# PSUM placement of the group-norm scratch (mean, reciprocal root, deviations) and the tensor engine's wait before each statistics product

A Trainium2 kernel in raw Bass, reviewed for correctness before it was run.

## The reference

~~~python
import numpy as np
import jax
import jax.numpy as jnp
def _softmax(x, axis=-1):
    return jax.nn.softmax(x, axis=axis)
def _gelu(x):
    return jax.nn.gelu(x, approximate=True)
def _silu(x):
    return jax.nn.silu(x)
def _sigmoid(x):
    return jax.nn.sigmoid(x)
def _layernorm(x, axis=-1, eps=1e-05):
    m = jnp.mean(x, axis=axis, keepdims=True)
    v = jnp.var(x, axis=axis, keepdims=True)
    return (x - m) / jnp.sqrt(v + eps)
def _scatter_add(tgt, idx, src, axis=0):
    return tgt.at[idx].add(src)
def _segment_sum(src, seg, n):
    return jax.ops.segment_sum(src, seg, n)
kernel_name = 'mk_conv_preact_d2_conv_nchw192_r2_73b36b'
def setup_inputs(seed: int=0):
    np.random.seed(seed)
    _w = jnp.asarray
    def _rec_inputs():
        import jax
        import jax.numpy as jnp
        _gk = jax.random.key(seed)
        x = -0.0001836 + 1 * jax.random.normal(jax.random.fold_in(_gk, 1), (4, 96, 128, 128), jnp.float32)
        return x
    x = _rec_inputs()
    def _L0_conv_setup():
        import jax, jax.numpy as jnp
        import numpy as np
        B, C, H, W = (8, 96, 128, 128)
        def _dwconv(x, w, pad):
            return jax.lax.conv_general_dilated(x, w, window_strides=(1, 1), padding=[(pad, pad), (pad, pad)], dimension_numbers=('NCHW', 'OIHW', 'NCHW'), feature_group_count=x.shape[1])
        key = jax.random.key(seed)
        k1, k2, k3, k4, k5 = jax.random.split(key, 5)
        x = jax.random.normal(k1, (B, C, H, W), dtype=jnp.float32)
        w1 = jax.random.normal(k2, (C, 1, 1, 1), dtype=jnp.float32) * 0.1
        w3 = jax.random.normal(k3, (C, 1, 3, 3), dtype=jnp.float32) * 0.1
        w5 = jax.random.normal(k4, (C, 1, 5, 5), dtype=jnp.float32) * 0.1
        alpha = jax.random.normal(k5, (4,), dtype=jnp.float32)
        return {'x': x, 'w1': w1, 'w3': w3, 'w5': w5, 'alpha': alpha}
    _L0_conv_all = _L0_conv_setup()
    _L0_conv_in = {k: v for k, v in _L0_conv_all.items() if k in ('w1', 'w3', 'w5', 'alpha')}
    del _L0_conv_all
    def _L1_conv_setup():
        import jax, jax.numpy as jnp
        import numpy as np
        from jax import lax
        key = jax.random.key(seed)
        k1, k2, k3 = jax.random.split(key, 3)
        B, C, H, W = (16, 96, 64, 64)
        x = jax.random.normal(k1, (B, C, H, W), dtype=jnp.float32)
        fan_in = 9.0
        bound = 1.0 / np.sqrt(fan_in)
        w = jax.random.uniform(k2, (1, 1, 3, 3), jnp.float32, -bound, bound)
        b = jax.random.uniform(k3, (1,), jnp.float32, -bound, bound)
        return {'x': x, 'w': w, 'b': b}
    _L1_conv_all = _L1_conv_setup()
    _L1_conv_in = {k: v for k, v in _L1_conv_all.items() if k in ('w', 'b')}
    del _L1_conv_all
    return {'x': x, 'L0_conv_w1': _L0_conv_in['w1'], 'L0_conv_w3': _L0_conv_in['w3'], 'L0_conv_w5': _L0_conv_in['w5'], 'L0_conv_alpha': _L0_conv_in['alpha'], 'L1_conv_w': _L1_conv_in['w'], 'L1_conv_b': _L1_conv_in['b']}
def reference(x, L0_conv_w1, L0_conv_w3, L0_conv_w5, L0_conv_alpha, L1_conv_w, L1_conv_b):
    import jax
    import jax.numpy as jnp
    def _L0_conv_ref(x, w1, w3, w5, alpha):
        import jax, jax.numpy as jnp
        import numpy as np
        B, C, H, W = (8, 96, 128, 128)
        def _dwconv(x, w, pad):
            return jax.lax.conv_general_dilated(x, w, window_strides=(1, 1), padding=[(pad, pad), (pad, pad)], dimension_numbers=('NCHW', 'OIHW', 'NCHW'), feature_group_count=x.shape[1])
        out1 = _dwconv(x, w1, 0)
        out3 = _dwconv(x, w3, 1)
        out5 = _dwconv(x, w5, 2)
        return alpha[0] * x + alpha[1] * out1 + alpha[2] * out3 + alpha[3] * out5
    def _L1_conv_ref(x, w, b):
        import jax, jax.numpy as jnp
        import numpy as np
        from jax import lax
        B, C, H, W = x.shape
        xr = x.reshape(B * C, 1, H, W)
        y = lax.conv_general_dilated(xr, w, window_strides=(1, 1), padding=((1, 1), (1, 1)), dimension_numbers=('NCHW', 'OIHW', 'NCHW'))
        y = y + b[None, :, None, None]
        return y.reshape(B, C, H, W)
    def _gn(v, G=32, eps=1e-05):
        B_, C_, H_, W_ = v.shape
        g = v.reshape(B_, G, C_ // G, H_, W_)
        m = jnp.mean(g, axis=(2, 3, 4), keepdims=True)
        s = jnp.var(g, axis=(2, 3, 4), keepdims=True)
        return ((g - m) / jnp.sqrt(s + eps)).reshape(v.shape)
    def _ln_c(v, eps=1e-06):
        m = jnp.mean(v, axis=1, keepdims=True)
        s = jnp.var(v, axis=1, keepdims=True)
        return (v - m) / jnp.sqrt(s + eps)
    def _ln_t(v, eps=1e-05):
        m = jnp.mean(v, axis=-1, keepdims=True)
        s = jnp.var(v, axis=-1, keepdims=True)
        return (v - m) / jnp.sqrt(s + eps)
    def _to_tokens(v):
        B_, C_, H_, W_ = v.shape
        return v.reshape(B_, C_, H_ * W_).transpose(0, 2, 1)
    def _from_tokens(t, like):
        B_, C_, H_, W_ = like.shape
        return t.transpose(0, 2, 1).reshape(B_, C_, H_, W_)
    x = x + _L0_conv_ref(_gn(x), L0_conv_w1, L0_conv_w3, L0_conv_w5, L0_conv_alpha)
    x = x + _L1_conv_ref(_gn(x), L1_conv_w, L1_conv_b)
    return x
_drawn_inputs = setup_inputs
def setup_inputs(seed=0):
    import zlib
    import numpy as np
    out = dict(_drawn_inputs(seed))
    spreads = {}
    factors = {}
    for name, (base, spread) in spreads.items():
        noise = np.random.default_rng([zlib.crc32(name.encode()), seed]).standard_normal(out[name].shape)
        drawn = base * np.exp(spread * noise) if base else spread * noise
        out[name] = jnp.asarray(drawn.astype(out[name].dtype))
    for name, factor in factors.items():
        out[name] = (out[name] * factor).astype(out[name].dtype)
    return out
~~~

## The kernel before

This version failed with a data race:

~~~text
PsumBankConflict: PSUM bank conflict (core 0): DVE WRITE(ps_h) and the earlier PE WRITE(ps_h) both use PSUM bank 6, partitions 0-31, and nothing orders them: the earlier instruction is PE instruction #24 and engine DVE is only synchronized with PE instructions through #15. Two engines may not access one 2048-byte PSUM bank within the same 32-partition quadrant at the same time, reads included and whether or not their bytes overlap (here partitions 0-63 on PE and 0-127 on DVE): the bank is one single-ported RAM per partition and the hardware does not arbitrate. On trn2 the NEFF runs to completion and NRT reports TRAINIUM_NC_ERROR_TYPE_PSUM_COLLISION (NRT_EXEC_COMPLETED_WITH_ERR, code 1004), a colliding read can return corrupted data and a colliding Activation or DVE write is mostly dropped; measured for every pairing of a PE write, an Activation read or write and a DVE read or write in one block, clean across quadrants and across banks. Order the two with a semaphore wait, or put them on different banks. (neuron-cc's scheduler fences such pairs, in a pass concourse does not run; Tile serializes the accesses to each PSUM bank.)
Prior Instruction I-748 :  PE Matmult out=[dt.float32@ps_h_set+368:[[512, 64], [1, 1]]] in=[dt.bfloat16@identb_set+96:[[97, 97], [1, 1]], dt.bfloat16@k_unscale_set:[[64, 97], [1, 64]]] start_tensor_calc=True stop_tensor_calc=True tile_size=(128, 64) tile_position=(0, 0)  update:S[halo_w_made]++1
[cut]
~~~

Parts that the change does not touch are left out, as marked.

~~~python
import concourse.bass as bass
from concourse import mybir
from contextlib import ExitStack
def preact_conv_stack(nc: bass.Bass, x: bass.AP, w1: bass.AP, w3: bass.AP, w5: bass.AP, alpha: bass.AP,
                      w_b: bass.AP, b_b: bass.AP, out: bass.AP):
    fp32 = mybir.dt.float32
    fp16 = mybir.dt.float16
    bf16 = mybir.dt.bfloat16
    i32 = mybir.dt.int32
    ALU = mybir.AluOpType
    ACT = mybir.ActivationFunctionType
    AX = mybir.AxisListType
    NB, C, H, W = x.shape
    GROUPS = 32
    CG = C // GROUPS
    NU = GROUPS // 2
    P = H
    R = H // 2
    K5 = 5
    PAD = K5 // 2
    WP = W + 2 * PAD
    NM = 2 * K5
    TOEP = 2 * R - 1
    NK = C + 1
    GN_EPS = 1e-5
    SUB = CG * W
    ROW = NB * CG * WP
    EDGE = ROW - 2 * PAD
    HX, HY, HBIAS = 60, 18, 32
    HROWS = (HX, HBIAS + 3)
    FAR = (2, 1)
    TAPS = (range(K5), range(1, K5 - 1))
    NX = 4
    NQ = NU + 3
    NF = 2
    WIN = 8
    RUN = (R + R // WIN - 1) * NM
    G_SCALE = 256.0
    W_SCALE = 2.0 ** 14
    ONE = 2.0 ** 15
    NCROSS = 3
    X, Y = 0, 1
    LO, HI = slice(0, R), slice(R, P)
    HALVES = (LO, HI)
    ctx = ExitStack()
    with ctx:
        def sb(name, shape, dt=fp32):
            return ctx.enter_context(nc.sbuf_tensor(name, shape, dt))
        def sem(name):
            return ctx.enter_context(nc.semaphore(name))
        diag_dram = nc.dram_tensor("diag_scratch", [NK, WIN, RUN], fp16, kind="Internal").ap()
        edge_dram = [nc.dram_tensor(f"edge_scratch{s}", [2, 2, 2, 2, FAR[s], ROW], fp16, kind="Internal").ap() for s in (X, Y)]
        k_w1 = sb("k_w1", [NK, 1])
        k_w3 = sb("k_w3", [NK, 3, 3])
        k_w5 = sb("k_w5", [NK, K5, K5])
        k_alpha = sb("k_alpha", [NK, 4])
        k_b = sb("k_b", [NK, 1])
        kern = sb("kern", [NK, K5, K5])
        k_mid = sb("k_mid", [NK, 1])
        k_max = sb("k_max", [NK, 1])
        k_min = sb("k_min", [NK, 1])
        k_abs = sb("k_abs", [NK, 1])
        k_pow = sb("k_pow", [NK, 1])
        k_inv = sb("k_inv", [NK, 1])
        k_bias = sb("k_bias", [NK, 3])
        k_rest2 = sb("k_rest2", [NK, 2])
        k_unscale = sb("k_unscale", [NK, R], bf16)
        diag = sb("diag", [NK, TOEP, NM], fp16)
        ident = sb("ident", [NK, NK], fp16)
        identb = sb("identb", [NK, NK], bf16)
        pick_x = sb("pick_x", [NK, 4, R], fp16)
        pick_y = sb("pick_y", [NK, 3, R], fp16)
        unscale = sb("unscale", [P, NU * CG + 1])
        ones_mean = sb("ones_mean", [P, R])
        ones_var = sb("ones_var", [P, R])
        eps_t = sb("eps_t", [P, 1])
        warm = sb("warm", [P, 1])
        halo_w = [sb("halo_wX", [P, NU * CG, 2, R], fp16), sb("halo_wY", [P, 2, R], fp16)]
        band3 = sb("band3", [P, R * NM], fp16)
        band5 = sb("band5", [P, 2, CG, R * NM], fp16)
        xt = sb("xt", [P, NX, NB, 2, CG, 2, W])
        gn_f = sb("gn_f", [P, 2 * NF, CG, 2, W])
        gn = [sb(f"gn{s}", [P, 2, 2, 2, NB, CG, WP], fp16) for s in "XY"]
        gn_hi = [t[:, :, 0, :, :, :, :] for t in gn]
        gn_lo = [t[:, :, 1, :, :, :, :] for t in gn]
        halo = [sb(f"halo{s}", [P, 2, NB, CG, WP], fp16) for s in "XY"]
        cross = sb("cross", [P, NCROSS, NB, W])
        stats = sb("stats", [P, 2, 2, NB, 2, 6])
        var = sb("var", [P, 2 * NB])
        std = sb("std", [P, 2 * NB])
        newton = sb("newton", [P, 2 * NB])
        g_mul = sb("g_mul", [P, 2, 2 * NB])
        g_add = sb("g_add", [P, 2, 2 * NB])
        ps = ctx.enter_context(nc.psum_tensor("ps", [P, CG, 2, 4 * W], fp32))
        ps_h = ctx.enter_context(nc.psum_tensor("ps_h", [P, 4 * W], fp32))
        mean = ps_h[:, 384:384 + 2 * NB]
        r0 = ps_h[:, 400:400 + 2 * NB]
        dev = ps_h[:, 416:416 + 8 * NB]
        ps_s = ctx.enter_context(nc.psum_tensor("ps_s", [P, 4 * W], fp32))
        k_in = sem("k_in")
        k_rest = sem("k_rest")
        diag_zero = sem("diag_zero")
        ident_ready = sem("ident_ready")
        picks_zero = sem("picks_zero")
        halo_w_zero = sem("halo_w_zero")
        halo_ones = sem("halo_ones")
        k_step = sem("k_step")
        picks_ready = sem("picks_ready")
        halo_w_made = sem("halo_w_made")
        halo_w_ready = sem("halo_w_ready")
        k_first_out = sem("k_first_out")
        k_last_out = sem("k_last_out")
        k_out = sem("k_out")
        const_ready = sem("const_ready")
        pads_zero = sem("pads_zero")
        band3_in = sem("band3_in")
        x_first_in = [sem(f"x_first_in{b}") for b in range(NB)]
        x_unit_in = [sem(f"x_unit_in{n}") for n in range(1, 4)]
        x_in = [sem(f"x_in{r}") for r in range(NX)]
        band_in = [sem(f"band_in{p}") for p in range(2)]
        stored = [sem(f"stored{r}") for r in range(NX)]
        edges_landed = [sem(f"edges_landed{s}") for s in "XY"]
        halo_in = [[sem(f"halo_in{s}{p}") for p in range(2)] for s in "XY"]
        conv_done = [sem("conv1_done"), sem("conv2_done")]
        evac_done = [sem("evac1_done"), sem("evac2_done")]
        cross_out = sem("cross_out")
        cross_added = sem("cross_added")
        stats_done = sem("stats_done")
        mean_done = sem("mean_done")
        dev_done = sem("dev_done")
        var_done = sem("var_done")
        std_done = sem("std_done")
        norm_step = sem("norm_step")
        affine_ready = sem("affine_ready")
        hi_done = [sem(f"hi_done{s}") for s in "XY"]
        f_done = [sem(f"f_done{s}") for s in "XY"]
        lo_split_done = [sem(f"lo_split_done{s}") for s in "XY"]
        lo_done = [sem(f"lo_done{s}") for s in "XY"]
        NORM_OPS = 8
        WARM_UP = 11
        LAST = NU - 1
        LAG = 2
        PERIODS = NU + LAG
        block = ctx.enter_context(nc.Block())
        def first_channel(i, g):
            return 4 * CG * (i // 2) + 2 * CG * g + CG * (i % 2)
        def x_of(i):
            return xt[:, (i // 2) % NX, :, i % 2, :, :, :]
        def q_of(s, i):
            if s == Y:
                return i + 3
            return i if i < 3 else i + 1
        def unit_of(s, n):
            i = n - 3 if s == Y else n if n < 3 else n - 1
            return i if 0 <= i < NU and q_of(s, i) == n else None
        def f_slot(s, i, b):
            if split(s, i):
                return (NF * s + b) % (2 * NF)
            return NF * s + (NB * i + b) % NF
        def crossed(i, c):
            return c < NCROSS if i < LAST else c >= CG - 2
        def crossed_to(i):
            return sum(crossed(n, c) for n in range(i + 1) for c in range(CG))
        def halo_landed(n):
            return 64 * (n // 2 + 1)
        def split(s, i):
            return (s, i) in ((X, 0), (Y, LAST))
        def edges_out(eng, s, i):
            p = i % 2
            pitch = gn[s][0:1, 0, 0, 0, 0, 0, :].ap[0][0]
            eng.wait_ge(lo_done[s], NB * (i + 1))
            if split(s, i):
                eng.wait_ge(lo_split_done[s], 2)
            eng.wait_ge(hi_done[s], NB * (i + 1))
            for side in range(2):
                if s == X:
                    for g in range(2):
                        row = R * g + (0, R - 2)[side]
                        src = gn[s][row:row + 2, p, :, 1 - side, :, :, :].rearrange("r h b c w -> r h (b c w)")
                        eng.dma_start(edge_dram[s][p, g, :, side, :, :].rearrange("h r e -> r h e"), src).then_inc(edges_landed[s], 16)
                else:
                    row = (0, R - 1)[side]
                    src = gn[s][row:row + 1, p, :, 1 - side, :, :, :]
                    eng.dma_start(edge_dram[s][p, :, :, side, 0, :],
                                  bass.AP(src.tensor, src.offset, [[R * pitch, 2], [2 * ROW, 2], [1, ROW]]))\
                       .then_inc(edges_landed[s], 16)
        def edges_in(eng, s, i):
            p = i % 2
            taps = TAPS[s]
            rows = 2 * FAR[s]
            n = rows * len(taps)
            eng.wait_ge(edges_landed[s], (64, 32)[s] * (i + 1))
            if i >= 2:
                eng.wait_ge(conv_done[s], 4 * CG * (i - 1))
            for g in range(2):
                src = edge_dram[s][p, g, 0, 0, 0:1, :]
                for at, parts in ((0, 2), (2, 1)):
                    eng.dma_start(halo[s][R * g + at * n:R * g + (at + parts) * n, p, :, :, :]
                                  .rearrange("r b c w -> r (b c w)")[:, 0:EDGE],
                                  bass.AP(src.tensor, src.offset + taps[0], [[ROW, parts * rows], [1, len(taps)], [1, EDGE]]))\
                       .then_inc(halo_in[s][p], 16)
        def load_unit(eng, n, b, done):
            for g in range(2):
                c = first_channel(n, g)
                eng.dma_start(xt[HALVES[g], (n // 2) % NX, b, n % 2, :, :, :].rearrange("p c e w -> p (c e) w"),
                              x[b, c:c + CG, :, :].rearrange("c (e p) w -> p (c e) w", e=2)).then_inc(done, 16)
        def load_pair(eng, m, b):
            for g in range(2):
                c = first_channel(2 * m, g)
                eng.dma_start(xt[HALVES[g], m % NX, b, :, :, :, :].rearrange("p u c e w -> p (u c e) w"),
                              x[b, c:c + 2 * CG, :, :].rearrange("c (e p) w -> p (c e) w", e=2)).then_inc(x_in[m % NX], 16)
        def store_unit(eng, n, b):
            for g in range(2):
                c = first_channel(n, g)
                eng.dma_start(out[b, c:c + CG, :, :].rearrange("c (e p) w -> p (c e) w", e=2),
                              xt[HALVES[g], (n // 2) % NX, b, n % 2, :, :, :].rearrange("p c e w -> p (c e) w"))\
                   .then_inc(stored[(n // 2) % NX], 16)
        def store_pair(eng, m, b):
            for g in range(2):
                c = first_channel(2 * m, g)
                eng.dma_start(out[b, c:c + 2 * CG, :, :].rearrange("c (e p) w -> p (c e) w", e=2),
                              xt[HALVES[g], m % NX, b, :, :, :, :].rearrange("p u c e w -> p (u c e) w"))\
                   .then_inc(stored[m % NX], 16)
        @block.sync
        def _(sp):
            with nc.allow_non_contiguous_dma(reason="a few small weights"):
                sp.dma_start(k_w5[0:C, :, :], w5.rearrange("c a h w -> c (a h) w")).then_inc(k_in, 16)
                sp.dma_start(k_w1[0:C, :], w1.rearrange("c a h w -> c (a h w)")).then_inc(k_in, 16)
                sp.dma_start(k_w3[C:NK, :, :], w_b.rearrange("c a h w -> c (a h) w")).then_inc(k_in, 16)
                sp.dma_start(k_b[C:NK, :], b_b.rearrange("(a n) -> a n", a=1)).then_inc(k_in, 16)
            for b in range(2, NB):
                load_unit(sp, 0, b, x_first_in[b])
            def save_runs(rows, to, done):
                src = diag[rows, R - R // WIN:R, :]
                dst = diag_dram[to:to + 1, :, :]
                n = rows.stop - rows.start
                sp.dma_start(bass.AP(dst.tensor, dst.offset, [[2 * WIN * RUN, n], [RUN, WIN], [1, RUN]]),
                             bass.AP(src.tensor, src.offset, [[src.ap[0][0], n], [-(R // WIN) * NM, WIN], [1, RUN]]))\
                  .then_inc(done, 16)
            def save_pair(m, done):
                for g in range(2):
                    k = first_channel(2 * m, g)
                    save_runs(slice(k, k + 2 * CG), 4 * CG * m + g, done)
            def load_band(i):
                m = i // 2
                sp.wait_ge(k_out if m else k_first_out, 32 * max(m, 1))
                if i >= 2:
                    sp.wait_ge(conv_done[X], 4 * CG * (i - 1))
                for c in range(CG):
                    k = 4 * CG * m + 2 * (CG * (i % 2) + c)
                    win = diag_dram[k:k + 1, :, :]
                    sp.dma_start(band5[:, i % 2, c, :],
                                 bass.AP(win.tensor, win.offset + (R // WIN - 1) * NM,
                                         [[RUN, 2 * WIN], [-NM, R // WIN], [1, R * NM]])).then_inc(band_in[i % 2], 16)
            sp.wait_ge(k_step, 14)
            save_pair(0, k_first_out)
            save_runs(slice(C, NK), C, k_last_out)
            load_band(0)
            for b in range(NB):
                load_unit(sp, 1, b, x_unit_in[0])
            edges_out(sp, X, 0)
            sp.wait_ge(k_last_out, 16)
            win = diag_dram[C:NK, :, :]
            for rows in HALVES:
                sp.dma_start(band3[rows, :], bass.AP(win.tensor, win.offset + (R // WIN - 1) * NM,
                                                     [[RUN, WIN], [-NM, R // WIN], [1, R * NM]])).then_inc(band3_in, 16)
            load_band(1)
            edges_in(sp, X, 0)
            save_pair(1, k_out)
            sp.wait_ge(halo_ones, 1)
            for b in range(NB):
                load_unit(sp, 3, b, x_unit_in[2])
            def unit_ready(n):
                sp.wait_ge(evac_done[Y], CG * (n + 1))
                sp.wait_ge(cross_added, crossed_to(n))
            def in_and_out(j, batches):
                m = (j + 3) // 2 if j % 2 else j // 2 - LAG
                for b in batches:
                    if j % 2 and 2 <= m < NU // 2:
                        if m >= NX:
                            sp.wait_ge(stored[m % NX], 128 * (m // NX))
                        load_pair(sp, m, b)
                    elif j % 2 == 0 and m >= 0:
                        unit_ready(2 * m + 1)
                        store_pair(sp, m, b)
                    elif j == PERIODS - 1:
                        unit_ready(LAST - 1)
                        store_unit(sp, LAST - 1, b)
            for j in range(PERIODS):
                y = j - LAG
                if 0 <= y < LAST:
                    edges_out(sp, Y, y)
                if 1 <= j < LAST:
                    load_band(j + 1)
                if j % 2 == 0 and 2 <= j < NU - 2:
                    save_pair(j // 2 + 1, k_out)
                if 0 <= y < LAST:
                    edges_in(sp, Y, y)
                in_and_out(j, (0, 1))
                if j + 1 < NU:
                    edges_out(sp, X, j + 1)
                in_and_out(j, (2,))
                if j + 1 < NU:
                    edges_in(sp, X, j + 1)
                in_and_out(j, (3,))
            unit_ready(LAST)
            for b in (0, 1):
                store_unit(sp, LAST, b)
            for r in range(NX):
                sp.wait_ge(stored[r], 256 if r < NX - 1 else 384)
        @block.tensor
        def _(pe):
            def tiles(s, c, weights, moving, first, last):
                for half in range(2):
                    for rows in HALVES:
                        to = rows if half == 0 else (HI if rows == LO else LO)
                        mm = nc.tensor.matmul(ps[to, c, half, :], weights(rows, half), moving(rows, half),
                                              start=first, stop=last)
                        if last:
                            mm.then_inc(conv_done[s], 1)
            def conv(s, i, c, only=None, statistics=None, mean_at=1, var_at=7):
                p = i % 2
                taps = TAPS[s]
                parts = [(t, m, gn_hi[s]) for t in taps for m in (t, K5 + t)] + [(t, t, gn_lo[s]) for t in taps]
                if c == 0:
                    pe.wait_ge(hi_done[s], NB * (i + 1))
                    if s == X:
                        pe.wait_ge(band_in[i % 2], 16 * CG * (i // 2 + 1))
                    elif i == 0:
                        pe.wait_ge(band3_in, 32)
                if s == X and i >= 3:
                    pe.wait_ge(evac_done[Y], CG * (i - 3) + c + 1)
                    if c < NCROSS:
                        pe.wait_ge(cross_out, NCROSS * (i - 3) + c + 1)
                elif s == X and i >= 1:
                    pe.wait_ge(evac_done[X], CG * (i - 1) + c + 1)
                elif s == Y:
                    pe.wait_ge(evac_done[X], CG * min(i + LAG, LAST) + c + 1)
                    if i + LAG > LAST:
                        pe.wait_ge(evac_done[Y], CG * (i - 1) + c + 1)
                        if c < NCROSS:
                            pe.wait_ge(cross_out, NCROSS * (i - 1) + c + 1)
                for n, (t, m, src) in enumerate(parts):
                    if only is not None and (src is gn_hi[s]) != (only == "hi"):
                        continue
                    if statistics is not None and n == mean_at:
                        mean_product(statistics)
                    if statistics is not None and n == var_at:
                        var_product(statistics)
                    if c == 0 and src is gn_lo[s] and t == taps[0]:
                        pe.wait_ge(lo_done[s], NB * (i + 1))
                        if split(s, i):
                            pe.wait_ge(lo_split_done[s], 2)
                    def band(rows, half):
                        return band5[rows, p, c, m::NM] if s == X else band3[rows, m::NM]
                    tiles(s, c, band, lambda rows, half: src[rows, p, half, :, c, t:t + W], n == 0, False)
            def edge(s, i, c):
                if c == 0:
                    pe.wait_ge(halo_in[s][i % 2], halo_landed(i))
                def used(rows):
                    return slice(rows.start, rows.start + HROWS[s])
                tiles(s, c, lambda rows, half: halo_w[s][used(rows), CG * i + c, half, :] if s == X else halo_w[s][used(rows), half, :],
                      lambda rows, half: halo[s][used(rows), i % 2, :, c, 0:W], False, True)
            def mean_product(n):
                if n > 0:
                    pe.wait_ge(norm_step, NORM_OPS * (n - 1) + 4)
                pe.wait_ge(stats_done, n + 1)
                for rows in HALVES:
                    nc.tensor.matmul(ps_s[rows, 0:8 * NB], ones_mean[rows, :],
                                     stats[rows, n % 2, :, :, :, :].rearrange("h s b e (d t) -> h (s b e d) t", d=2)[:, :, 1],
                                     start=True, stop=True).then_inc(mean_done, 1)
            def var_product(n):
                pe.wait_ge(dev_done, n + 1)
                for rows in HALVES:
                    nc.tensor.matmul(ps_s[rows, 0:24 * NB], ones_var[rows, :],
                                     stats[rows, n % 2, :, :, :, :].rearrange("h s b e t -> h (s b e t)"),
                                     start=True, stop=True).then_inc(var_done, 1)
            def halo_weights():
                pe.wait_ge(ident_ready, 3)
                pe.wait_ge(picks_ready, 9)
                for g, rows in enumerate(HALVES):
                    def of_half(t):
                        return t[:, 0:C].rearrange("k (m g u) -> k m g u", g=2, u=2 * CG)[:, :, g, :]
                    for q in range(4):
                        nc.tensor.matmul(ps_h[rows, 64 * q:64 * q + NU * CG], pick_x[:, q, :], of_half(ident),
                                         start=True, stop=True)
                    for q in range(3):
                        nc.tensor.matmul(ps_h[rows, 256 + 4 * q:257 + 4 * q], pick_y[:, q, :], ident[:, C:NK],
                                         start=True, stop=True)
                    nc.tensor.matmul(ps_h[rows, 320:320 + NU * CG], k_unscale[:, :], of_half(identb),
                                     start=True, stop=True)
                    nc.tensor.matmul(ps_h[rows, 320 + NU * CG:321 + NU * CG], k_unscale[:, :], identb[:, C:NK],
                                     start=True, stop=True).then_inc(halo_w_made, 1)
            pe.wait_ge(const_ready, 3)
            for _ in range(WARM_UP):
                nc.tensor.matmul(ps[LO, 2, 0, 0:R], ones_mean[LO, :], ones_mean[LO, :], start=True, stop=True)
            mean_product(0)
            var_product(0)
            pe.wait_ge(pads_zero, 8)
            halo_weights()
            for _ in range(WARM_UP):
                nc.tensor.matmul(ps[LO, 2, 0, 0:R], ones_mean[LO, :], ones_mean[LO, :], start=True, stop=True)
            for i in range(PERIODS):
                if i == 0:
                    for c in range(CG):
                        conv(X, i, c, "hi")
                    mean_product(1)
                    conv(X, i, 0, "lo")
                    var_product(1)
                    for c in range(1, CG):
                        conv(X, i, c, "lo")
                    pe.wait_ge(halo_w_ready, 9)
                    mean_product(2)
                    for c in range(CG):
                        edge(X, i, c)
                    var_product(2)
                elif i == 1:
                    conv(X, i, 0)
                    conv(X, i, 1)
                    mean_product(3)
                    conv(X, i, 2)
                    var_product(3)
                    for c in range(CG):
                        edge(X, i, c)
                elif i < NU:
                    conv(X, i, 0, None, i + 2 if i > 2 else None)
                    conv(X, i, 1)
                    edge(X, i, 0)
                    edge(X, i, 1)
                    conv(X, i, 2)
                    edge(X, i, 2)
                if i >= LAG:
                    conv(Y, i - LAG, 0, None, i + 2 if i == LAG or i == NU else None, 0, 5)
                    conv(Y, i - LAG, 1)
                    if i - LAG < LAST:
                        edge(Y, i - LAG, 0)
                    conv(Y, i - LAG, 2)
                    if i - LAG == LAST:
                        edge(Y, i - LAG, 0)
                    edge(Y, i - LAG, 1)
                    edge(Y, i - LAG, 2)
        @block.scalar
        def _(act):
            with nc.allow_non_contiguous_dma(reason="a few small weights"):
                act.dma_start(k_w3[0:C, :, :], w3.rearrange("c a h w -> c (a h) w")).then_inc(k_in, 16)
                act.dma_start(k_alpha[0:C, :], alpha.rearrange("(a n) -> a n", a=1).to_broadcast([C, 4])).then_inc(k_in, 16)
            for b in range(2):
                load_unit(act, 0, b, x_first_in[b])
            act.wait_ge(const_ready, 3)
            nc.scalar.activation(warm[:, :], eps_t[:, :], ACT.Sqrt)
            def root(n):
                act.wait_ge(norm_step, NORM_OPS * n + 4)
                nc.scalar.activation(std[:, :], var[:, :], ACT.Sqrt, bias=eps_t[:, 0:1]).then_inc(std_done, 1)
            def normalize(s, i, batches=range(NB), both=True):
                n = q_of(s, i)
                at = NB * s
                act.wait_ge(affine_ready, n + 1)
                if i == 0:
                    act.wait_ge(pads_zero, 8)
                if i >= 2:
                    act.wait_ge(conv_done[s], 4 * CG * (i - 1))
                for b in batches:
                    k = NB * i + b
                    by = dict(bias=g_add[:, n % 2, at + b:at + b + 1], scale=g_mul[:, n % 2, at + b:at + b + 1])
                    src = x_of(i)[:, b, :, :, :]
                    if both:
                        if k >= NF:
                            act.wait_ge(lo_done[s], k - NF + 1)
                        if i == 1 - s:
                            act.wait_ge(lo_done[X], NB)
                            act.wait_ge(lo_split_done[X], 2)
                        nc.scalar.activation(gn_f[:, f_slot(s, i, b), :, :, :], src, ACT.Identity, **by)
                    nc.scalar.activation(gn_hi[s][:, i % 2, :, b, :, PAD:PAD + W].rearrange("p e c w -> p c e w"), src,
                                         ACT.Identity, **by).then_inc(hi_done[s], 1)
            def cross_over(i, c):
                act.wait_ge(conv_done[Y], 4 * CG * i + 4 * (c + 1))
                if i >= 1:
                    act.wait_ge(cross_added, NCROSS * (i - 1) + min(c, NCROSS - 1) + 1)
                for to, frm in ((LO, HI), (HI, LO)):
                    cr = nc.scalar.activation(cross[to, c, :, :].rearrange("p b w -> p (b w)"), ps[frm, c, 1, :], ACT.Identity,
                                              scale=unscale[frm, NU * CG:NU * CG + 1])
                cr.then_inc(cross_out, 1)
            def halo_weights():
                act.wait_ge(halo_w_made, 2)
                act.wait_ge(halo_w_zero, 1)
                nc.scalar.copy(unscale[:, :], ps_h[:, 320:321 + NU * CG]).then_inc(halo_w_ready, 1)
                made = ps_h[:, 0:256].rearrange("p (q n) -> p n q", q=4)
                for q in range(4):
                    nc.scalar.copy(halo_w[X][:, :, (1, 1, 0, 0)[q], (0, 1, R - 2, R - 1)[q]], made[:, 0:NU * CG, q])\
                      .then_inc(halo_w_ready, 1)
                for q, half, at in ((0, 1, slice(0, 1)), (2, 1, slice(1, R)), (1, 0, slice(R - 1, R)), (2, 0, slice(0, R - 1))):
                    nc.scalar.copy(halo_w[Y][:, half, at], ps_h[:, 256 + 4 * q:257 + 4 * q].to_broadcast([P, at.stop - at.start]))\
                      .then_inc(halo_w_ready, 1)
            root(0)
            normalize(X, 0, both=False)
            halo_weights()
            act.wait_ge(x_unit_in[0], 96)
            for b in range(NB):
                load_unit(act, 2, b, x_unit_in[1])
            root(1)
            normalize(X, 1)
            root(2)
            normalize(X, 2)
            root(3)
            normalize(Y, 0)
            for j in range(2, NU + 1):
                y = j - LAG
                root(j + 2)
                if y >= 1 and NCROSS == CG:
                    cross_over(y - 1, CG - 1)
                if j + 1 < NU:
                    normalize(X, j + 1)
                    normalize(Y, j - 1, (0, 1, 2))
                    cross_over(y, 0)
                    normalize(Y, j - 1, (3,))
                    cross_over(y, 1)
                else:
                    normalize(Y, j - 1, both=j < NU)
                    cross_over(y, 0)
                    cross_over(y, 1)
            for c in range(2, NCROSS):
                cross_over(LAST - 1, c)
            edges_out(act, Y, LAST)
            edges_in(act, Y, LAST)
            for c in range(CG - 2, CG):
                cross_over(LAST, c)
            act.wait_ge(evac_done[Y], CG * NU)
            act.wait_ge(cross_added, crossed_to(LAST))
            for b in (2, 3):
                store_unit(act, LAST, b)
        @block.vector
        def _(dve):
# ... lines 533 to 554 left out
            def deviations(n):
                halves = stats[:, n % 2, :, :, :, :].rearrange("h s b e (d t) -> h (s b) (e d) t", d=2)[:, :, :, 1]
                dve.wait_ge(mean_done, 2 * (n + 1))
                nc.vector.tensor_reduce(mean, ps_s[:, 0:8 * NB].rearrange("h (b e) -> h b e", e=4),
                                        AX.X, ALU.add).then_inc(norm_step, 1)
                dve.wait_ge(norm_step, NORM_OPS * n + 1)
                by_sub = dev.rearrange("h (b e) -> h b e", e=4)
                mean_of = mean.unsqueeze(2).to_broadcast([P, 2 * NB, 4])
                nc.vector.tensor_tensor(by_sub, halves, mean_of, ALU.subtract).then_inc(norm_step, 1)
                dve.wait_ge(norm_step, NORM_OPS * n + 2)
                nc.vector.tensor_tensor(halves, halves, mean_of, ALU.subtract).then_inc(norm_step, 1)
                dve.wait_ge(norm_step, NORM_OPS * n + 3)
                nc.vector.scalar_tensor_tensor(out=halves, in0=by_sub, scalar=float(SUB // 2), in1=halves,
                                               op0=ALU.mult, op1=ALU.mult).then_inc(dev_done, 1)
            def affine(n):
                dve.wait_ge(var_done, 2 * (n + 1))
                sums = ps_s[:, 0:24 * NB].rearrange("h (b e t) -> h b e t", e=4, t=3)[:, :, :, 1:3]
                nc.vector.tensor_reduce(var[:, :], sums, AX.XY, ALU.add).then_inc(norm_step, 1)
                dve.wait_ge(std_done, n + 1)
                nc.vector.reciprocal(r0, std[:, :]).then_inc(norm_step, 1)
                dve.wait_ge(norm_step, NORM_OPS * n + 5)
                nc.vector.scalar_tensor_tensor(out=newton[:, :], in0=var[:, :], scalar=GN_EPS, in1=r0,
                                               op0=ALU.add, op1=ALU.mult).then_inc(norm_step, 1)
                dve.wait_ge(norm_step, NORM_OPS * n + 6)
                nc.vector.scalar_tensor_tensor(out=newton[:, :], in0=newton[:, :], scalar=-0.5 * G_SCALE, in1=r0,
                                               op0=ALU.mult, op1=ALU.mult).then_inc(norm_step, 1)
                dve.wait_ge(norm_step, NORM_OPS * n + 7)
                for s in (X, Y):
                    last = unit_of(s, n - 2)
                    if last is not None:
                        dve.wait_ge(hi_done[s], NB * (last + 1))
                nc.vector.scalar_tensor_tensor(out=g_mul[:, n % 2, :], in0=newton[:, :], scalar=1.5 * G_SCALE, in1=r0,
                                               op0=ALU.add, op1=ALU.mult).then_inc(norm_step, 1)
                dve.wait_ge(norm_step, NORM_OPS * n + 8)
                nc.vector.scalar_tensor_tensor(out=g_add[:, n % 2, :], in0=mean, scalar=-1.0, in1=g_mul[:, n % 2, :],
                                               op0=ALU.mult, op1=ALU.mult).then_inc(affine_ready, 1)
            def evacuate(s, i, c, parts=(0, 1, 2)):
                dve.wait_ge(conv_done[s], 4 * CG * i + 4 * (c + 1))
# ... lines 593 to 607 left out
            def whole_part(s, i):
                n = q_of(s, i)
                at = NB * s
                dve.wait_ge(affine_ready, n + 1)
                if i == LAST:
                    dve.wait_ge(lo_done[X], NB * NU)
# ... lines 614 to 819 left out
_INS = ["x", "L0_conv_w1", "L0_conv_w3", "L0_conv_w5", "L0_conv_alpha", "L1_conv_w", "L1_conv_b"]
def kernel(**inputs):
# ... lines 822 to 827 left out
    for name in _INS:
        a = _np.ascontiguousarray(inputs[name])
        arrays[f"in_{name}_dram"] = a
        args.append(nc.dram_tensor(f"in_{name}_dram", a.shape, _mybir.dt.from_np(a.dtype), kind="ExternalInput").ap())
    args.append(nc.dram_tensor("out_0_dram", inputs["x"].shape, _mybir.dt.float32, kind="ExternalOutput").ap())
# ... lines 833 to 836 left out
~~~

## The change

The three small normalisation temporaries move out of the bank that holds the halo-weight products and into the bank that already receives the mean and variance products. One bank then carries the whole statistics handshake between the tensor and vector engines, and the other carries only the halo weights. Because the vector engine now uses the statistics bank until the affine coefficients are finished, each mean product waits for the previous unit's `affine_ready` instead of an intermediate `norm_step` count.

~~~diff
--- before.py
+++ after.py
@@ -92,12 +92,12 @@
         g_mul = sb("g_mul", [P, 2, 2 * NB])
         g_add = sb("g_add", [P, 2, 2 * NB])
         ps = ctx.enter_context(nc.psum_tensor("ps", [P, CG, 2, 4 * W], fp32))
         ps_h = ctx.enter_context(nc.psum_tensor("ps_h", [P, 4 * W], fp32))
-        mean = ps_h[:, 384:384 + 2 * NB]
-        r0 = ps_h[:, 400:400 + 2 * NB]
-        dev = ps_h[:, 416:416 + 8 * NB]
         ps_s = ctx.enter_context(nc.psum_tensor("ps_s", [P, 4 * W], fp32))
+        mean = ps_s[:, 384:384 + 2 * NB]
+        r0 = ps_s[:, 400:400 + 2 * NB]
+        dev = ps_s[:, 416:416 + 8 * NB]
         k_in = sem("k_in")
         k_rest = sem("k_rest")
         diag_zero = sem("diag_zero")
         ident_ready = sem("ident_ready")
@@ -362,9 +362,9 @@
                 tiles(s, c, lambda rows, half: halo_w[s][used(rows), CG * i + c, half, :] if s == X else halo_w[s][used(rows), half, :],
                       lambda rows, half: halo[s][used(rows), i % 2, :, c, 0:W], False, True)
             def mean_product(n):
                 if n > 0:
-                    pe.wait_ge(norm_step, NORM_OPS * (n - 1) + 4)
+                    pe.wait_ge(affine_ready, n)
                 pe.wait_ge(stats_done, n + 1)
                 for rows in HALVES:
                     nc.tensor.matmul(ps_s[rows, 0:8 * NB], ones_mean[rows, :],
                                      stats[rows, n % 2, :, :, :, :].rearrange("h s b e (d t) -> h (s b e d) t", d=2)[:, :, 1],
~~~

## The check

The check is the build for the chip, then a run in the instruction-level simulator with its race detector on. The run must end, and the outputs must be finite and agree with the reference within bounds. The ways it can end:

A. it passes
B. a data race: two accesses to the same memory (SBUF, PSUM or DRAM) that nothing orders, a PSUM bank conflict among them
C. a semaphore race: a wait that different increments can meet, or an increment or clear that is not ordered with a wait and can change what the wait sees
D. deadlock or hang: instructions wait on each other for ever, whether the build finds the cycle, the simulator stops, or the run times out
E. NaN or inf turns up in an output or on the way
F. wrong values: finite, but they differ from the reference by more than the check allows
G. a read of memory that was never written or still holds another tile's data, or an access out of bounds
H. the build refuses the kernel: no space, an operand or instruction that the hardware rules do not allow, or a check of the builder such as low-precision accumulation
I. the chip stops the program with an error

## The review, before the run

**Bank `ps_h`.** After the change its visible users are the PE matmuls of `halo_weights` and the ScalarE copies. The copies wait on `act.wait_ge(halo_w_made, 2)`, with one increment on the last matmul of each half. The earlier conflict was `r0` of `affine(0)` against these matmuls: DVE was synchronised through PE instruction 15, which is 11 warm-ups plus four statistics products. That DVE write has left the bank.

**Bank `ps_s`, one unit n.**
- PE `mean_product(n)` writes columns 0–31. DVE `deviations(n)` starts behind `mean_done >= 2(n+1)`, with two increments per unit.
- DVE then writes `mean` (384–391) and `dev` (416–447) and reads both. Its fourth operation follows `norm_step >= 8n+3` and raises `dev_done`.
- PE `var_product(n)` waits `dev_done >= n+1` and writes columns 0–95. No DVE access to the bank is open then.
- DVE `affine(n)` begins with `var_done >= 2(n+1)`. It reduces the sums, writes and reads `r0` (400–407), and reads `mean` last in the `g_add` operation, which raises `affine_ready`.
- PE `mean_product(n+1)` waits `affine_ready >= n+1`. The old threshold `NORM_OPS * (n - 1) + 4` is reached before the `r0` and `mean` accesses, so by itself it would not cover them; the new wait is sufficient.

**Counts.** `norm_step` gets three increments in `deviations` and five in `affine`, matching `NORM_OPS = 8`. `affine_ready` gets one per unit, from DVE only. The new wait implies the old one, so PE loses no ordering.

**Deadlock from the later wait.** `affine(n-1)` also needs ScalarE `root(n-1)` and older `hi_done` counts.
- n=1: `conv(X,0,*,"hi")` needs `hi_done`, so `affine_ready >= 1` already holds.
- n=2: `root(1)` follows `halo_weights`, which PE has already awaited with `halo_w_ready >= 9`. It also follows `x_unit_in[0] >= 96`, a load that needs nothing from PE.
- n=3: `conv(X,1,0)` needs `normalize(X,1)`. `root(2)` is next on ScalarE, and `affine(2)` needs only `hi_done[X] >= 4`.
- n=4: `conv(Y,0,0)` first waits for `hi_done[Y]`, whose producer waited `affine_ready >= 4`.
- n=5..17: `conv(X,n-2,0)` needs `normalize(X,n-2)`, which waited `affine_ready >= n`.
- n=18: `conv(Y,14,0)` needs `normalize(Y,14)`, which waited `affine_ready >= 18`.

The DVE position of each `affine(n-1)` was already required by the old wait, so no new cycle appears.

**Data surviving `start=True`.** `mean` is written before `var_product(n)` and read after it. The Trainium skill's page "PSUM — Partial Sum Buffer" says a first matmul clears the written bits over bank and quadrants, not the data. The DVE columns do not overlap 0–95, and no accumulating matmul targets them. `halo_weights` uses the same property when ScalarE reads earlier products after later starts.

**Operand rules.** Each visible DVE instruction has at most one PSUM tensor input: `mean_of` with `halves`, `by_sub` with `halves`, `r0` with `var` or `newton`, and `mean` with `g_mul`. All PSUM writes are fp32. The space is six banks for `ps` plus one each for `ps_h` and `ps_s`, eight in all.

**Same-engine reuse.** Rewriting `mean` or `dev` for the next unit comes after a round trip through PE. `r0` is ordered the same way and by `norm_step`.

**Numerics.** Formulas and dtypes are unchanged, and every scratch column is written before it is read.

**Least trust.** The omitted DVE and GpSimd sections were never exercised past the earlier stop. Another access to `ps_s`, or an unrelated ordering gap, could sit there. The partial wait `act.wait_ge(x_unit_in[0], 96)` against 128 in-flight increments is also unusual, but the visible code only uses it to delay loads of a different slot.

A 0.80, B 0.07, C 0.03, D 0.04, E 0.01, F 0.03, G 0.01, H 0.01, I 0.00

Forecast: A

## The result

The version failed with a semaphore race.

~~~text
SemaphoreRace: Activation (I-6179) waits for semaphore $121 x_unit_in1 >= 96, which can be met by SP (I-68) (incremented it to 16), SP (I-69) (incremented it to 32), SP (I-70) (incremented it to 48), SP (I-71) (incremented it to 64), SP (I-72) (incremented it to 80), SP (I-73) (incremented it to 96) and also by SP (I-70) (incremented it to 48), SP (I-71) (incremented it to 64), SP (I-72) (incremented it to 80), SP (I-73) (incremented it to 96), SP (I-74) (incremented it to 112), SP (I-75) (incremented it to 128): on hardware the wait may pass after either.
~~~

## The repair

A later version passed the same check. Against the failing version:

~~~diff
--- before.py
+++ after.py
@@ -488,19 +488,19 @@
                 for q in range(4):
                     nc.scalar.copy(halo_w[X][:, :, (1, 1, 0, 0)[q], (0, 1, R - 2, R - 1)[q]], made[:, 0:NU * CG, q])\
                       .then_inc(halo_w_ready, 1)
                 for q, half, at in ((0, 1, slice(0, 1)), (2, 1, slice(1, R)), (1, 0, slice(R - 1, R)), (2, 0, slice(0, R - 1))):
                     nc.scalar.copy(halo_w[Y][:, half, at], ps_h[:, 256 + 4 * q:257 + 4 * q].to_broadcast([P, at.stop - at.start]))\
                       .then_inc(halo_w_ready, 1)
             root(0)
             normalize(X, 0, both=False)
             halo_weights()
-            act.wait_ge(x_unit_in[0], 96)
+            act.wait_ge(x_unit_in[0], 128)
             for b in range(NB):
                 load_unit(act, 2, b, x_unit_in[1])
             root(1)
             normalize(X, 1)
             root(2)
             normalize(X, 2)
             root(3)
             normalize(Y, 0)
             for j in range(2, NU + 1):
~~~

## Why

**The fault.** The line at fault is `act.wait_ge(x_unit_in[0], 96)` on the Activation engine. The diff does not touch it, so it was already in the version before.

**The increments.** The semaphore is raised by `load_unit(sp, 1, b, x_unit_in[0])` inside `for b in range(NB):`. With `NB` = 4 and one DMA per `g in range(2)`, that makes eight DMAs, each with `.then_inc(done, 16)`. The total is 8 × 16 = 128. The tool message shows the same thing: eight consecutive SP instructions, I-68 to I-75, counting from 16 up to 128. In code order I-68 and I-69 belong to `b` = 0, and I-74 and I-75 to `b` = 3.

**Why the wait is ambiguous.** The wait asks for 96, which is six completions out of eight. SP issues the eight loads one after another with no wait between them, so nothing orders their completions. The message names two sets of six that meet the wait: I-68 to I-73, and I-70 to I-75. In the first the `b` = 3 loads may still be in flight; in the second the `b` = 0 loads may be. Passing the wait therefore does not tell Activation which loads have landed. That is the semaphore race.

**Why it appeared only now.** In the version before, the simulator stopped at a DVE write to `ps_h` that conflicted with the earlier PE instruction #24. Counting on PE, 11 warm-up matmuls and four statistics products make 15. The nine halo-weight matmuls of the first half bring it to 24, which is the one that shows `update:S[halo_w_made]++1`. DVE was synchronised through #15, the last product of `var_product(0)`, so by the visible code the refused write is `r0` in `affine(0)`. Activation's `normalize(X, 0, both=False)` stands before the 96 wait in code order and waits for `affine_ready` to reach 1, which the last operation of `affine(0)` raises. The earlier run therefore ended before Activation could reach that line. The change moved `mean`, `r0` and `dev` into `ps_s`, the reported conflict did not return, and the run reached the older fault.

**The repair.** It is one line: 96 becomes 128. Only all eight increments together can reach 128, so exactly one set of completions meets the wait. The loads it waits for are issued on SP after waits on `k_step` and `k_first_out`. No line shown makes those depend on Activation passing this point, and the passing run shows that no deadlock followed. The repair has no unrelated lines. It does not touch `ps_s` or the `affine_ready` wait, and both stand in the version that passed.

**Cure or silence.** The repair makes the wait definite, so it cures the race and does not hide it. The price is that the loads of unit 2 are issued only after the last load of unit 1. What directly follows the wait is `load_unit(act, 2, b, x_unit_in[1])`. It writes `xt` slot (2 // 2) % 4 = 1, while unit 1 lies in slot 0, so no memory conflict is visible there.

**Not settled.** The evidence does not show why the tool chose those two sets among the possible ones. It does not show what the left-out vector lines wait for before they read unit 1. It does not show what the later start of the unit 2 loads costs in time. Removing the wait might also remove the race; that is not run.

## On a chip

The ambiguity is real on a chip: the Trainium skill's page "DMA: Bandwidth & Descriptors" says that completion is not FIFO per issuing engine, and that with several in flight on one semaphore an intermediate count does not tell which bytes landed. By the visible code the wait only paces loads into a different `xt` slot, and `normalize(X, 1)` has its own `affine_ready` wait, so varying timing is more likely than wrong values. This rests on that page and the code; the left-out vector lines could change it.

## The review in hindsight

The review found the line and dismissed it: "The partial wait `act.wait_ge(x_unit_in[0], 96)` against 128 in-flight increments is also unusual, but the visible code only uses it to delay loads of a different slot." It assumed that a wait guarding no visible data cannot fail the check. Letter C is defined by the wait itself: "a wait that different increments can meet". The review had both numbers, 96 and 128, and the issuing loop has no wait between its eight DMAs, so six of eight could arrive in more than one combination. That was enough to choose C, which got 0.03.

The n=2 step of the deadlock list also used this wait, asking only whether its loads depend on PE, not whether the count is definite.

The review put its main distrust in the omitted sections, although this fault stood in printed code. Its trace of the `ps_s` handshake agrees with the outcome: the reported bank conflict did not return, and the repair left that part alone.

## What to carry to other kernels

For every wait on a semaphore that several DMAs raise, add the increments that can be in flight together to those already known to have landed. A threshold between the two counts can be met by different subsets, even when all the DMAs come from one queue, so wait for the full count or give each transfer its own semaphore. Apply this also to waits that only pace later work, because the checker judges the wait whether or not it guards data. When a change clears an early failure, read the unchanged waits just behind the old stopping point, since the run that stopped there did not test them.
